# Rework of how each batch's own block of the adapter-by-labeler product is selected and transposed, with the bank order, counters and buffers that follow from it

A Trainium2 kernel in raw Bass, reviewed for correctness before it was run.

## The reference

~~~python
import numpy as np
import jax
import jax.numpy as jnp
def _softmax(x, axis=-1):
    return jax.nn.softmax(x, axis=axis)
def _gelu(x):
    return jax.nn.gelu(x, approximate=True)
def _silu(x):
    return jax.nn.silu(x)
def _sigmoid(x):
    return jax.nn.sigmoid(x)
def _layernorm(x, axis=-1, eps=1e-05):
    m = jnp.mean(x, axis=axis, keepdims=True)
    v = jnp.var(x, axis=axis, keepdims=True)
    return (x - m) / jnp.sqrt(v + eps)
def _scatter_add(tgt, idx, src, axis=0):
    return tgt.at[idx].add(src)
def _segment_sum(src, seg, n):
    return jax.ops.segment_sum(src, seg, n)
kernel_name = 'mk_cond_resid_d4_seqx_r8_1dbbbb'
def setup_inputs(seed: int=0):
    np.random.seed(seed)
    _w = jnp.asarray
    def _rec_inputs():
        import jax
        import jax.numpy as jnp
        _rk = jax.random.key(seed)
        x = -0.000125 + 0.9999 * jax.random.normal(jax.random.fold_in(_rk, 1), (8, 128, 512), jnp.float32)
        _lenS = 128 - jax.random.randint(jax.random.fold_in(_rk, 7), (8,), 0, max(1, 128 // 4) + 1, jnp.int32)
        _lenS2 = 128 - jax.random.randint(jax.random.fold_in(_rk, 8), (8,), 0, max(1, 128 // 4) + 1, jnp.int32)
        condB_codebook = -0.0625 + 0.715345 * jax.random.normal(jax.random.fold_in(_rk, 11), (8,), jnp.float32)
        itok_B_3_7 = jax.random.randint(jax.random.fold_in(_rk, 12), (8,), 3, 8, jnp.int32)
        itok_B_0_2 = jax.random.randint(jax.random.fold_in(_rk, 13), (8,), 0, 3, jnp.int32)
        itok_B_0_7 = jax.random.randint(jax.random.fold_in(_rk, 14), (8,), 0, 8, jnp.int32)
        return (x, condB_codebook, itok_B_3_7, itok_B_0_2, itok_B_0_7)
    x, condB_codebook, itok_B_3_7, itok_B_0_2, itok_B_0_7 = _rec_inputs()
    def _L0_cond_setup():
        import jax, jax.numpy as jnp
        import numpy as np
        GROUP = 128
        LORA_ALPHA = 32.0
        LORA_RANK = 64
        key = jax.random.key(seed)
        k1, k2, k3, k4 = jax.random.split(key, 4)
        O, I = (512, 512)
        x = jax.random.normal(k1, (4, 256, I), dtype=jnp.float32)
        weight = jax.random.normal(k2, (O, I), dtype=jnp.float32) * 0.02
        wg = weight.reshape(O, I // GROUP, GROUP)
        scale_log = jnp.log(jnp.clip(jnp.max(jnp.abs(wg), axis=2, keepdims=True), 1e-05))
        codebook = jnp.array([-1.0, -0.25, 0.0, 1.0], dtype=jnp.float32)
        lora_A = jax.random.normal(k3, (LORA_RANK, I), dtype=jnp.float32) * 0.02
        lora_B = jax.random.normal(k4, (O, LORA_RANK), dtype=jnp.float32) * 0.02
        return {'x': x, 'weight': weight, 'scale_log': scale_log, 'codebook': codebook, 'lora_A': lora_A, 'lora_B': lora_B}
    _L0_cond_all = _L0_cond_setup()
    _L0_cond_in = {k: v for k, v in _L0_cond_all.items() if k in ('weight', 'scale_log', 'lora_A', 'lora_B')}
    del _L0_cond_all
    def _L1_cond_setup():
        import jax, jax.numpy as jnp
        import numpy as np
        RANK = 16
        ALPHA = 16.0
        SCALING = ALPHA / RANK
        N_ADAPTERS = 8
        IN_F = 512
        OUT_F = 512
        BATCH = 4
        SEQ = 256
        key = jax.random.key(seed)
        kx, ka, kb, ki = jax.random.split(key, 4)
        x = jax.random.normal(kx, (BATCH, SEQ, IN_F), dtype=jnp.float32)
        A = jax.random.normal(ka, (N_ADAPTERS, OUT_F, RANK), dtype=jnp.float32) * 0.02
        B = jax.random.normal(kb, (N_ADAPTERS, RANK, IN_F), dtype=jnp.float32) * 0.02
        adapter_ids = jax.random.randint(ki, (BATCH,), 0, N_ADAPTERS, dtype=jnp.int32)
        return {'x': x, 'A': A, 'B': B, 'adapter_ids': adapter_ids}
    _L1_cond_all = _L1_cond_setup()
    _L1_cond_in = {k: v for k, v in _L1_cond_all.items() if k in ('A', 'B')}
    del _L1_cond_all
    def _L2_cond_setup():
        import jax, jax.numpy as jnp
        import numpy as np
        B, S, D_IN, D_OUT = (4, 256, 512, 512)
        R, NUM_LABELERS = (32, 5)
        LORA_SCALING = 16 / 32
        key = jax.random.key(seed)
        k1, k2, k3, k4, k5 = jax.random.split(key, 5)
        x = jax.random.normal(k1, (B, S, D_IN), dtype=jnp.float32)
        labeler_index = jax.random.randint(k2, (B,), 0, NUM_LABELERS, dtype=jnp.int64)
        W = jax.random.normal(k3, (D_OUT, D_IN), dtype=jnp.float32) * 0.02
        lora_A = jax.random.normal(k4, (NUM_LABELERS, D_IN, R), dtype=jnp.float32) * 0.02
        lora_B_w = jax.random.normal(k5, (D_OUT, R), dtype=jnp.float32) * 0.02
        return {'x': x, 'labeler_index': labeler_index, 'W': W, 'lora_A': lora_A, 'lora_B_w': lora_B_w}
    _L2_cond_all = _L2_cond_setup()
    _L2_cond_in = {k: v for k, v in _L2_cond_all.items() if k in ('W', 'lora_A', 'lora_B_w')}
    del _L2_cond_all
    def _L3_cond_setup():
        import jax, jax.numpy as jnp
        import numpy as np
        TOP_K = 2
        LANG_BIAS = 5.0
        SCALING = 32.0 / 16.0
        LANGUAGE_PAD_ID = -1
        key = jax.random.key(seed)
        ks = jax.random.split(key, 6)
        B, T, D, O, E, R = (4, 256, 512, 512, 8, 16)
        x = jax.random.normal(ks[0], (B, T, D), dtype=jnp.float32)
        language_ids = jax.random.randint(ks[1], (B,), 0, E).astype(jnp.int64)
        W = jax.random.normal(ks[2], (O, D), dtype=jnp.float32) * (1.0 / np.sqrt(D))
        Wr = jax.random.normal(ks[3], (E, D), dtype=jnp.float32) * (1.0 / np.sqrt(D))
        A = jax.random.normal(ks[4], (E, R, D), dtype=jnp.float32) * (1.0 / np.sqrt(D))
        Bm = jax.random.normal(ks[5], (O, R), dtype=jnp.float32) * 0.0
        Bm = jnp.broadcast_to(Bm, (E, O, R)) + jax.random.normal(ks[5], (E, O, R), dtype=jnp.float32) * 0.02
        return {'x': x, 'language_ids': language_ids, 'W': W, 'Wr': Wr, 'A': A, 'B': Bm}
    _L3_cond_all = _L3_cond_setup()
    _L3_cond_in = {k: v for k, v in _L3_cond_all.items() if k in ('W', 'Wr', 'A', 'B')}
    del _L3_cond_all
    return {'x': x, 'condB_codebook': condB_codebook, 'itok_B_3_7': itok_B_3_7, 'itok_B_0_2': itok_B_0_2, 'itok_B_0_7': itok_B_0_7, 'L0_cond_weight': _L0_cond_in['weight'], 'L0_cond_scale_log': _L0_cond_in['scale_log'], 'L0_cond_lora_A': _L0_cond_in['lora_A'], 'L0_cond_lora_B': _L0_cond_in['lora_B'], 'L1_cond_A': _L1_cond_in['A'], 'L1_cond_B': _L1_cond_in['B'], 'L2_cond_W': _L2_cond_in['W'], 'L2_cond_lora_A': _L2_cond_in['lora_A'], 'L2_cond_lora_B_w': _L2_cond_in['lora_B_w'], 'L3_cond_W': _L3_cond_in['W'], 'L3_cond_Wr': _L3_cond_in['Wr'], 'L3_cond_A': _L3_cond_in['A'], 'L3_cond_B': _L3_cond_in['B']}
def reference(x, condB_codebook, itok_B_3_7, itok_B_0_2, itok_B_0_7, L0_cond_weight, L0_cond_scale_log, L0_cond_lora_A, L0_cond_lora_B, L1_cond_A, L1_cond_B, L2_cond_W, L2_cond_lora_A, L2_cond_lora_B_w, L3_cond_W, L3_cond_Wr, L3_cond_A, L3_cond_B):
    import jax
    import jax.numpy as jnp
    def _L0_cond_ref(x, weight, scale_log, codebook, lora_A, lora_B):
        import jax, jax.numpy as jnp
        import numpy as np
        GROUP = 128
        LORA_ALPHA = 32.0
        LORA_RANK = 64
        O, I = weight.shape
        lora_delta = lora_B @ lora_A * (LORA_ALPHA / LORA_RANK)
        cb = codebook / jnp.clip(jnp.max(jnp.abs(codebook)), 1e-08)
        scale = jnp.exp(scale_log)
        wg = (weight + lora_delta).reshape(O, I // GROUP, GROUP)
        normalized = wg / scale
        thresholds = (cb[:-1] + cb[1:]) * 0.5
        idx = jnp.searchsorted(thresholds, normalized, side='left')
        quantized = cb[idx]
        w = jax.lax.stop_gradient(quantized - normalized) + normalized
        w_q = (w * scale).reshape(O, I)
        w_eff = w_q + lora_delta
        return x @ w_eff.T
    def _L1_cond_ref(x, A, B, adapter_ids):
        import jax, jax.numpy as jnp
        import numpy as np
        RANK = 16
        ALPHA = 16.0
        SCALING = ALPHA / RANK
        N_ADAPTERS = 8
        IN_F = 512
        OUT_F = 512
        BATCH = 4
        SEQ = 256
        B_sel = B[adapter_ids]
        A_sel = A[adapter_ids]
        Bx = jnp.einsum('bni,bri->bnr', x, B_sel)
        out = jnp.einsum('bnr,bor->bno', Bx, A_sel)
        return out * SCALING
    def _L2_cond_ref(x, labeler_index, W, lora_A, lora_B_w):
        import jax, jax.numpy as jnp
        import numpy as np
        B, S, D_IN, D_OUT = (4, 256, 512, 512)
        R, NUM_LABELERS = (32, 5)
        LORA_SCALING = 16 / 32
        base = jnp.einsum('bsi,oi->bso', x, W)
        labelers_A = lora_A[labeler_index]
        low = jnp.einsum('bsi,bir->bsr', x, labelers_A)
        delta = jnp.einsum('bsr,or->bso', low, lora_B_w) * LORA_SCALING
        return base + delta
    def _L3_cond_ref(x, language_ids, W, Wr, A, B):
        import jax, jax.numpy as jnp
        import numpy as np
        TOP_K = 2
        LANG_BIAS = 5.0
        SCALING = 32.0 / 16.0
        LANGUAGE_PAD_ID = -1
        base = jnp.einsum('btd,od->bto', x, W)
        E = Wr.shape[0]
        logits = jnp.einsum('btd,ed->bte', x.astype(jnp.float32), Wr.astype(jnp.float32))
        expert_targets = language_ids
        valid = expert_targets >= 0
        tgt = jnp.where(valid, expert_targets, 0)
        bias = jax.nn.one_hot(tgt, E, dtype=logits.dtype) * LANG_BIAS
        bias = jnp.where(valid[:, None], bias, 0.0)
        logits = logits + bias[:, None, :]
        topw, topi = jax.lax.top_k(logits, TOP_K)
        weights = jax.nn.softmax(topw, axis=-1)
        gates = jnp.sum(jax.nn.one_hot(topi, E, dtype=weights.dtype) * weights[..., None], axis=-2)
        gates = gates.astype(x.dtype)
        h = jnp.einsum('btd,erd->bter', x, A)
        lora_out = jnp.einsum('bter,bte,eor->bto', h, gates, B)
        return base + SCALING * lora_out
    x = x + _L0_cond_ref(x, L0_cond_weight, L0_cond_scale_log, condB_codebook, L0_cond_lora_A, L0_cond_lora_B)
    x = x + _L1_cond_ref(x, L1_cond_A, L1_cond_B, itok_B_3_7)
    x = x + _L2_cond_ref(x, itok_B_0_2, L2_cond_W, L2_cond_lora_A, L2_cond_lora_B_w)
    x = x + _L3_cond_ref(x, itok_B_0_7, L3_cond_W, L3_cond_Wr, L3_cond_A, L3_cond_B)
    return x
_drawn_inputs = setup_inputs
def setup_inputs(seed=0):
    import zlib
    import numpy as np
    out = dict(_drawn_inputs(seed))
    spreads = {}
    factors = {'L2_cond_lora_A': 2.829, 'L2_cond_lora_B_w': 2.823, 'L3_cond_Wr': 3.993}
    for name, (base, spread) in spreads.items():
        noise = np.random.default_rng([zlib.crc32(name.encode()), seed]).standard_normal(out[name].shape)
        drawn = base * np.exp(spread * noise) if base else spread * noise
        out[name] = jnp.asarray(drawn.astype(out[name].dtype))
    for name, factor in factors.items():
        out[name] = (out[name] * factor).astype(out[name].dtype)
    return out
~~~

## The kernel before

This version passed the check below.

Parts that the change does not touch are left out, as marked.

~~~python
from contextlib import ExitStack
import concourse.bass as bass
from concourse import mybir
F32 = mybir.dt.float32
F32R = mybir.dt.float32r
I32 = mybir.dt.int32
U32 = mybir.dt.uint32
ALU = mybir.AluOpType
ACT = mybir.ActivationFunctionType
AX = mybir.AxisListType
P = 128
HI, LO = 0, 1
PASSES = ((HI, HI), (HI, LO), (LO, HI))
def layer_chain(nc, x, codebook, adapter_id, labeler_id, language_id, W0, scale_log, LA0, LB0, A1, B1, W2, L2, R2,
                W3, Wr, A3, B3, out):
    NB, T, D = x.shape
    KT = D // P
    G = KT
    RL0 = LA0.shape[0]
    RA = A1.shape[2]
    RB = L2.shape[2]
    E, RE = A3.shape[0], A3.shape[1]
    NC = E + E * RE
    V = RB + RA
    QW = D + NC
    RW = QW + NB * V
    QP = QW // 2
    RP = RW // 3
    XW = QW + D
    SW = 2 * NC
    NCB = codebook.shape[0]
    assert (T, D, NC, V, RB * KT, NCB, E) == (P, 512, 136, 48, P, 8, 8) and RW % 3 == 0
    LORA0_SCALE, L2_SCALE, L3_SCALE, LANG_BIAS = 0.5, 0.5, 2.0, 5.0
    LO_ROW = 64
    VW = LO_ROW + V
    NS, NOUT = 3, 3
    WARM_UPS, WARM_AGAIN = 13, 15
    ctx = ExitStack()
    with ctx:
        at = [(nc.sbuf_base + 63) // 64 * 64]
        def put(name, shape, dt, offset):
            return nc.alloc_sbuf_tensor_at(name, shape, dt, offset=offset)
        def sb(name, shape, dt=F32):
            n = 4
            for s in shape[1:]:
# ... lines 46 to 53 left out
        x_a, _ = sb("x_first_half", [P, NB // 2, D])
        x_b = put("x_second_half", [P, NB // 2, D], F32, w3_at)
        early_at = at[0]
        lb, _ = sb("lb", [P, KT, RL0])
        la, _ = sb("la", [RL0, D])
        la_s, _ = sb("la_split", [RL0, 2, D], F32R)
        lbt_s, _ = sb("lbt_split", [RL0, 2, D], F32R)
        a3, _ = sb("a3", [P, D])
        b1, _ = sb("b1", [P, D])
        l2, _ = sb("l2", [P, KT, NB, RB])
        early_end = at[0]
        r2, _ = sb("r2", [P, KT, RB])
        b3, _ = sb("b3", [P, KT, E, RE])
        xt, xt_at = sb("xt_split", [P, 2, NB, KT, T], F32R)
        kb = D * 4
        r2_s = put("r2_split", [P, 2, KT, RB], F32R, xt_at + kb)
        a1 = put("a1", [P, KT, NB, RA], F32, xt_at + 3 * kb)
        a1_s = put("a1_split", [P, 2, KT, P], F32R, xt_at + 4 * kb)
        wr = put("wr", [E, D], F32, xt_at + 8 * kb)
        al_kept = put("al_kept", [P, NB, RB], F32, xt_at + 6 * kb)
        al_own = put("al_own", [P, RB], F32, xt_at + 7 * kb)
        al_s = put("al_split", [RB, 2, P], F32R, xt_at + 7 * kb + RB * 4)
        w0_s, _ = sb("w0_split", [P, 2, KT, D], F32R)
        pc, _ = sb("p3c_w2_then_r", [P, 2, KT, XW], F32R)
        qc, _ = sb("qc_split", [P, 2, KT, RW], F32R)
        b3t, _ = sb("b3t_split", [P, 2, D], F32R)
        t1 = put("t1_split", [P, 2, QW], F32R, w2_at)
        t2, _ = sb("t2_split", [RB, 2, QW], F32R)
        s_hi = put("s_hi", [VW, NS, QW], F32R, early_at)
        s_lo = put("s_lo", [V, NS, QW], F32R, early_at + NS * QW * 4)
        assert early_end - early_at >= 2 * NS * QW * 4, (early_end - early_at)
        outs = put("out_rows", [P, NOUT, D], F32, w0_at)
        ld, _ = sb("ld", [P, KT, D])
        nrm, _ = sb("normalized", [P, G, KT, P])
        acc, acc_at = sb("level_sum", [P, 2, KT, P])
        bia, _ = sb("level_biased", [P, 2, KT, P])
        ident, _ = sb("ident", [P, P])
        diag, _ = sb("diag", [P, NB, RB])
        iota_i, _ = sb("iota_i", [P, E], I32)
        iota, _ = sb("iota", [P, E])
        ids_a, _ = sb("ids_adapter", [1, NB], I32)
        ids_l, _ = sb("ids_labeler", [1, NB], I32)
        lang_i, _ = sb("lang_i", [P, NB], I32)
        lang, _ = sb("lang", [P, NB])
        lbias, _ = sb("lang_bias", [P, NB, E])
        cb, _ = sb("cb", [P, NCB])
        cbn, _ = sb("cbn", [P, NCB])
        thr, _ = sb("thr", [P, NCB])
        step, _ = sb("step", [P, NCB])
        tiny, _ = sb("tiny", [P, 4])
        slog, _ = sb("slog", [P, KT, G])
        scale, _ = sb("scale", [P, KT, G])
        rscale, _ = sb("rscale", [P, KT, G])
        vn = put("v_rows", [P, 2, P], F32R, acc_at)
        vt = put("v_cols", [P, 2, T], F32R, acc_at + 2 * P * 4)
        lg, _ = sb("logits", [P, E])
        top, _ = sb("top", [P, 8])
# ... lines 111 to 113 left out
        gate, _ = sb("gate", [P, 3, E])
        hg = put("h_gated", [P, 2, E * RE], F32, acc_at + 4 * P * 4)
        hgt = put("hgt_split", [P, 2, T], F32R, acc_at + 6 * P * 4)
        ps = ctx.enter_context(nc.psum_tensor("ps", [P, 8, 512], F32))
        def sem(name):
            return ctx.enter_context(nc.semaphore(name))
        ld_ids, ld_lang, ld_cb, ld_scale, ld_lb, ld_la = (
            sem(f"loaded_{n}") for n in ("ids", "lang", "cb", "scale", "lb", "la"))
        ld_w3 = [sem(f"loaded_w3_{i}") for i in range(2)]
        ld_w2 = [sem(f"loaded_w2_{i}") for i in range(2)]
        ld_w0 = [sem(f"loaded_w0_{i}") for i in range(2)]
        ld_wr, ld_a3, ld_b3, ld_r2, ld_b1, ld_l2, ld_a1 = (
            sem(f"loaded_{n}") for n in ("wr", "a3", "b3", "r2", "b1", "l2", "a1"))
        ld_x = [sem(f"loaded_x_{i}") for i in range(2)]
        s_loaded = [sem(f"s_loaded_{i}") for i in range(NS)]
        stored = [sem(f"stored_{i}") for i in range(NOUT)]
        made = sem("constants_made")
        s_zeroed = sem("s_rows_zeroed")
        eye3, eye2 = sem("w3_plus_identity"), sem("w2_plus_identity")
        shifted, eye_ld = sem("w0_plus_ld"), sem("ld_plus_identity")
        diag_made = sem("diag_made")
        w2_hi, w2_low = sem("w2_hi"), sem("w2_lo")
        la_hi, la_lo = sem("la_hi"), sem("la_lo")
        a1_hi, a1_lo = sem("a1_hi"), sem("a1_lo")
        l2_hi, l2_lo = sem("l2_hi"), sem("l2_lo")
        r2_hi, r2_lo = sem("r2_hi"), sem("r2_lo")
        al_kept_own = sem("al_own")
        filled, high, low = sem("bank_filled"), sem("bank_high"), sem("bank_low")
        exped, dve_chain = sem("scale_exp"), sem("dve_chain")
        rs_ready, q_n0 = sem("rscale_ready"), sem("quant_first_normal")
        q_n, q_sum, q_bias, q_err, q_fin = (sem(f"quant_{n}") for n in ("normal", "sum", "bias", "err", "fin"))
        w0_hi, w0_lo = sem("w0_hi"), sem("w0_lo")
        small_done, v_hi, v_lo, vt_up, vt_copied, z_small, z_main = (
            sem(n) for n in ("small_done", "v_hi", "v_lo", "v_turned", "v_copied", "z_small", "z_main"))
        gap_ready, exp_done, hg_ready, hgt_up, hgt_hi, hgt_lo, main_done, out_copied = (
            sem(n) for n in ("gap_ready", "exp_done", "hg_ready", "hg_turned", "hgt_hi", "hgt_lo", "main_done",
                             "out_copied"))
        USES = (["lbt"] + [f"p3_{i}" for i in range(KT)] + ["c0", "c1"] + [f"ld{i}" for i in range(KT)] + ["t2a", "t2b"]
                + [f"qc{i}{h}" for i in range(KT) for h in "ab"]
                + ["al", "b1t", "b3t", "alt", "t1a", "t1b"] + [f"r{g}{c}" for g in range(G // 2) for c in range(3)]
                + [f"x{b}" for b in range(NB)] + [f"r{g}{c}" for g in range(G // 2, G) for c in range(3)])
        AT = {n: i for i, n in enumerate(USES)}
        NO_LOW = [f"ld{i}" for i in range(KT)]
        HIGHS = {n: len([m for m in USES[:i + 1] if m != "al"]) for i, n in enumerate(USES)}
        LOWS = {n: len([m for m in USES[:i + 1] if m not in NO_LOW]) for i, n in enumerate(USES)}
        def bank(name):
            return ps[:, AT[name] % 8]
        def place(name):
            u = ps[:, AT[name] % 8]
            if name == "lbt":
                return u[0:RL0, :], lbt_s[:, :, :], LORA0_SCALE
            if name[0] == "c":
                j = 2 * int(name[1])
                return (u[:, 0:2 * NC].rearrange("p (k n) -> p k n", k=2), pc[:, :, j:j + 2, D:QW], 1.0)
            if name.startswith("p3"):
                return u, pc[:, :, int(name[3]), 0:D], 1.0
            if name.startswith("qc"):
                h = "ab".index(name[3])
                return u[:, 0:QP], qc[:, :, int(name[2]), h * QP:(h + 1) * QP], 1.0
            if name[0] == "x":
                return u.rearrange("p (k t) -> p k t", k=KT), xt[:, :, int(name[1])], 1.0
            if name == "b1t":
                return u.rearrange("p (k b r) -> p k b r", k=KT, b=NB), own_cols[:, :, :, :, RB:V], 1.0
            if name == "alt":
                return u[0:RB, 0:P], al_s[:, :, :], 1.0
            if name == "b3t":
                return u, b3t[:, :, :], L3_SCALE
            if name[0] == "t":
                h = "ab".index(name[2])
                if name[1] == "1":
                    return u[:, 0:QP], t1[:, :, h * QP:(h + 1) * QP], 1.0
                return u[0:RB, 0:QP], t2[:, :, h * QP:(h + 1) * QP], L2_SCALE
            if name[0] == "r":
                c = int(name[2])
                return u[:, 0:RP], pc[:, :, int(name[1]), c * RP:(c + 1) * RP], 1.0
            raise KeyError(name)
        after = [(len(USES) + i) % 8 for i in range(8)]
        MAIN, SMALL, VT_BANK, HGT_BANK = after[0:2] + after[5:6], after[2:4], after[6], after[7]
        BESIDE = [[["qc0a", "qc0b"], ["qc1a"], ["qc1b"], ["qc2a"], ["qc2b"], ["qc3a"], ["qc3b"]],
                  [["al"], ["b1t"], ["b3t", "alt"], ["t1a"], ["t1b"], ["r00"], ["r01"]]]
        own_cols = qc[:, :, :, QW:RW].rearrange("p s k (b n) -> p s k b n", n=V)
        l2_cols = own_cols[:, :, :, :, 0:RB]
        def main_parts(b):
            if b < NB - 1:
                return [(MAIN[b % 3], 0, D)]
            return [(MAIN[b % 3], 0, D // 2), (MAIN[(b + 1) % 3], D // 2, D)]
        def rows(w):
            return w.rearrange("(k p) n -> p k n", p=P)
        block = ctx.enter_context(nc.Block())
        @block.sync
        def _(sp):
            sp.dma_start(cb[:], codebook.partition_broadcast(P)).then_inc(ld_cb, 16)
            sp.dma_start(lb[:], rows(LB0)).then_inc(ld_lb, 16)
            sp.dma_start(la[:], LA0).then_inc(ld_la, 16)
            for i in range(2):
# ... lines 209 to 233 left out
            sp.dma_start(x_a[:], x[0:NB // 2].rearrange("b t d -> t b d")).then_inc(ld_x[0], 16)
            sp.wait_ge(filled, AT[f"p3_{KT - 1}"] + 1)
            sp.dma_start(x_b[:], x[NB // 2:NB].rearrange("b t d -> t b d")).then_inc(ld_x[1], 16)
            sp.dma_start(lang_i[:], language_id.partition_broadcast(P)).then_inc(ld_lang, 16)
            sp.wait_ge(low, LOWS["b1t"])
            for s in range(NS):
                for dst, half in ((s_hi[0:RB, s], HI), (s_hi[LO_ROW:LO_ROW + RB, s], HI), (s_lo[0:RB, s], LO)):
                    sp.dma_start(dst.bitcast(F32), t2[0:RB, half].bitcast(F32)).then_inc(s_loaded[s], 16)
            sp.wait_ge(low, LOWS["t1b"])
            sp.wait_ge(s_zeroed, 1)
            for b in range(NB + NOUT):
                if b < NB:
                    if b >= NS:
                        sp.wait_ge(z_main, b - NS + 1)
                    s = b % NS
                    for dst, half in ((s_hi[RB:V, s], HI), (s_hi[LO_ROW + RB:VW, s], HI), (s_lo[RB:V, s], LO)):
                        sp.dma_start(dst.bitcast(F32), t1[b * RA:(b + 1) * RA, half].bitcast(F32)).then_inc(s_loaded[s], 16)
                o = b - NOUT
                if o >= 0:
                    for i, (_, a, e) in enumerate(main_parts(o)):
                        sp.wait_ge(out_copied, o + 1 + i)
                        sp.dma_start(out[o, :, a:e], outs[:, o % NOUT, a:e]).then_inc(stored[o % NOUT], 16)
            for s in range(NOUT):
                sp.wait_ge(stored[s], 16 * sum(len(main_parts(b)) for b in range(s, NB, NOUT)))
        @block.gpsimd
        def _(pool):
            pool.memset(ident[:], 0.0).then_inc(made, 1)
            pool.wait_ge(made, 1)
            pool.affine_select(out=ident[:], in_=ident[:], compare_op=ALU.not_equal, fill=1.0, base=0,
                               pattern=[[-1, P]], channel_multiplier=1).then_inc(made, 1)
            pool.wait_ge(made, 2)
            for k in range(KT):
                if k % 2 == 0:
                    pool.wait_ge(ld_w3[k // 2], 16)
                pool.tensor_tensor(w3[:, k, k * P:(k + 1) * P], w3[:, k, k * P:(k + 1) * P], ident[:], ALU.add)\
                    .then_inc(eye3, 1)
            pool.iota(iota_i[:], [[1, E]], base=0, channel_multiplier=0).then_inc(diag_made, 1)
            pool.memset(diag[:], 1.0).then_inc(diag_made, 1)
            pool.wait_ge(diag_made, 2)
            pool.affine_select(out=diag[:], in_=diag[:], compare_op=ALU.is_ge, fill=0.0, base=RA - 1,
                               pattern=[[RA, NB], [0, RB]], channel_multiplier=-1).then_inc(diag_made, 1)
            pool.wait_ge(diag_made, 3)
            pool.affine_select(out=diag[:], in_=diag[:], compare_op=ALU.is_ge, fill=0.0, base=0,
                               pattern=[[-RA, NB], [0, RB]], channel_multiplier=1).then_inc(diag_made, 1)
            for k in range(KT):
                if k % 2 == 0:
                    pool.wait_ge(ld_w2[k // 2], 16)
                pool.tensor_tensor(w2[:, k, k * P:(k + 1) * P], w2[:, k, k * P:(k + 1) * P], ident[:], ALU.add)\
                    .then_inc(eye2, 1)
            for k in range(KT):
                pool.wait_ge(w2_hi, k + 1)
                pool.tensor_tensor(pc[:, LO, k, QW:XW], w2[:, k], pc[:, HI, k, QW:XW].bitcast(F32), ALU.subtract)\
                    .then_inc(w2_low, 1)
            pool.wait_ge(rs_ready, 1)
            pool.wait_ge(shifted, KT)
            for g in range(1, G):
                pool.tensor_tensor(nrm[:, g], w0[:, :, g * P:(g + 1) * P],
                                   rscale[:, :, g:g + 1].to_broadcast([P, KT, P]), ALU.mult).then_inc(q_n, 1)
            def add_back(g):
                cols = w0[:, :, g * P:(g + 1) * P]
                pool.wait_ge(q_err, g + 1)
                pool.tensor_tensor(cols, cols, nrm[:, g], ALU.add).then_inc(q_fin, 1)
            def finish(g):
                cols = w0[:, :, g * P:(g + 1) * P]
                pool.wait_ge(q_fin, 3 * g + 1)
                pool.tensor_tensor(cols, cols, scale[:, :, g:g + 1].to_broadcast([P, KT, P]), ALU.mult)\
                    .then_inc(q_fin, 1)
                pool.wait_ge(q_fin, 3 * g + 2)
                if g == 0:
                    pool.wait_ge(eye_ld, KT)
                pool.tensor_tensor(cols, cols, ld[:, :, g * P:(g + 1) * P], ALU.add).then_inc(q_fin, 1)
            def w0_low(g):
                pool.wait_ge(w0_hi, g + 1)
# ... lines 307 to 318 left out
                               a1_s[:, HI].rearrange("p k n -> p (k n)").bitcast(F32), ALU.subtract)\
                .then_inc(a1_lo, 1)
            for g in (0, 2):
                add_back(g)
                finish(g)
                add_back(g + 1)
                w0_low(g)
                finish(g + 1)
                w0_low(g + 1)
            pool.wait_ge(low, LOWS["b1t"])
            pool.wait_ge(w0_lo, G)
            pool.memset(s_hi[RB:LO_ROW].bitcast(F32), 0.0).then_inc(s_zeroed, 1)
        @block.scalar
        def _(act):
            def hi_of(name):
                if name == "al":
                    return
                act.wait_ge(filled, AT[name] + 1)
                if name in NO_LOW:
                    act.activation(ld[:, int(name[2])], bank(name), ACT.Copy).then_inc(high, 1)
                else:
                    src, dst, by = place(name)
                    act.activation(dst[:, HI], src, ACT.Copy, scale=by).then_inc(high, 1)
            def add_step(pair, s):
                for par in range(2):
                    act.wait_ge(q_sum, 14 * pair + 2 * s + par + 1)
                    act.activation(bia[:, par], acc[:, par], ACT.Identity, bias=step[:, 5 - s:6 - s])\
                        .then_inc(q_bias, 1)
            def w0_high(g):
                act.wait_ge(q_fin, 3 * g + 3)
                act.activation(w0_s[:, HI, :, g * P:(g + 1) * P], w0[:, :, g * P:(g + 1) * P], ACT.Copy)\
                    .then_inc(w0_hi, 1)
            act.wait_ge(ld_la, 16)
            act.activation(la_s[:, HI], la[:], ACT.Copy).then_inc(la_hi, 1)
            for n in USES[:AT["c0"]]:
                hi_of(n)
            act.wait_ge(ld_r2, 16)
            act.activation(r2_s[:, HI], r2[:], ACT.Copy).then_inc(r2_hi, 1)
            hi_of("c0")
            hi_of("c1")
            for k in range(KT):
                act.wait_ge(eye2, k + 1)
                act.activation(pc[:, HI, k, QW:XW], w2[:, k], ACT.Copy).then_inc(w2_hi, 1)
                hi_of(f"ld{k}")
                if k == 1:
# ... lines 364 to 367 left out
            act.wait_ge(ld_l2, 16 * NB)
            act.activation(l2_cols[:, HI], l2[:], ACT.Copy).then_inc(l2_hi, 1)
            for pair in range(2):
                for s in range(7):
# ... lines 372 to 387 left out
            def v_high(b):
                act.wait_ge(small_done, b + 1)
                if b >= 2:
                    act.wait_ge(vt_up, b - 1)
                act.activation(vn[:, b % 2, 0:V], ps[:, SMALL[b % 2], SW - V:SW], ACT.Copy).then_inc(v_hi, 1)
            def v_turned(b):
                act.wait_ge(vt_up, b + 1)
                if b >= 2:
                    act.wait_ge(z_main, b - 1)
                act.activation(vt[0:VW, b % 2], ps[0:VW, VT_BANK, 0:T], ACT.Copy).then_inc(vt_copied, 1)
            def gate_exp(b):
                act.wait_ge(gap_ready, b + 1)
                act.activation(gw[:, 1:2], gw[:, 0:1], ACT.Exp).then_inc(exp_done, 1)
            def hgt_high(b):
                act.wait_ge(hgt_up, b + 1)
                if b >= 1:
                    act.wait_ge(main_done, b)
                act.activation(hgt[:, HI], ps[:, HGT_BANK, 0:T], ACT.Copy).then_inc(hgt_hi, 1)
            def out_copy(b):
                if b >= NOUT:
                    act.wait_ge(stored[b % NOUT], 16 * (b // NOUT))
                for i, (bk, a, e) in enumerate(main_parts(b)):
                    act.wait_ge(main_done, b + 1 + i)
                    act.activation(outs[:, b % NOUT, a:e], ps[:, bk, 0:e - a], ACT.Copy).then_inc(out_copied, 1)
            v_high(0)
            v_high(1)
# ... lines 414 to 423 left out
                    v_high(b + 1)
                hgt_high(b)
                if b + 1 < NB:
                    v_turned(b + 1)
            out_copy(NB - 1)
        @block.vector
        def _(dve):
            chain = [0]
            def link(ins):
                chain[0] += 1
                ins.then_inc(dve_chain, 1)
                dve.wait_ge(dve_chain, chain[0])
            def lo_of(name):
                if name in NO_LOW:
                    return
                if name == "al":
                    dve.wait_ge(filled, AT[name] + 1)
                    dve.wait_ge(diag_made, 4)
                    dve.tensor_tensor(al_kept[:], bank(name)[:, 0:NB * RB].rearrange("p (b r) -> p b r", b=NB), diag[:],
                                      ALU.mult).then_inc(low, 1)
                    dve.wait_ge(low, LOWS[name])
                    dve.tensor_reduce(al_own[:], al_kept[:].rearrange("p b r -> p r b"), AX.X, ALU.add)\
                        .then_inc(al_kept_own, 1)
                    return
                dve.wait_ge(high, HIGHS[name])
                src, dst, by = place(name)
                hi = dst[:, HI].bitcast(F32)
                if by == 1.0:
                    dve.tensor_tensor(dst[:, LO], src, hi, ALU.subtract).then_inc(low, 1)
                else:
                    dve.scalar_tensor_tensor(dst[:, LO], src, by, hi, ALU.mult, ALU.subtract).then_inc(low, 1)
            dve.wait_ge(ld_cb, 16)
            link(dve.tensor_reduce(tiny[:, 0:1], cb[:], AX.X, ALU.max))
            link(dve.tensor_reduce(tiny[:, 1:2], cb[:], AX.X, ALU.min))
            link(dve.tensor_scalar(tiny[:, 1:2], tiny[:, 1:2], -1.0, 1e-8, ALU.mult, ALU.max))
            link(dve.tensor_tensor(tiny[:, 0:1], tiny[:, 0:1], tiny[:, 1:2], ALU.max))
            link(dve.reciprocal(tiny[:, 2:3], tiny[:, 0:1]))
            link(dve.tensor_scalar(cbn[:], cb[:], tiny[:, 2:3], None, ALU.mult))
            link(dve.tensor_tensor(thr[:, 0:7], cbn[:, 0:7], cbn[:, 1:8], ALU.add))
            link(dve.tensor_scalar(thr[:, 0:7], thr[:, 0:7], 0.5, None, ALU.mult))
            link(dve.tensor_tensor(step[:, 0:7], cbn[:, 1:8], cbn[:, 0:7], ALU.subtract))
            dve.wait_ge(la_hi, 1)
# ... lines 466 to 484 left out
            for k in range(KT):
                if k % 2 == 0:
                    dve.wait_ge(ld_w0[k // 2], 16)
                dve.wait_ge(high, HIGHS[f"ld{k}"])
                dve.tensor_tensor(w0[:, k], w0[:, k], ld[:, k], ALU.add).then_inc(shifted, 1)
            def level(pair, s):
                i = 6 - s
                for par in range(2):
                    n = nrm[:, 2 * pair + par].rearrange("p k n -> p (k n)")
                    a = acc[:, par].rearrange("p k n -> p (k n)")
                    if s == 0:
                        dve.wait_ge(*((q_n, 2 * pair + par) if pair + par else (q_n0, 1)))
                        if pair:
                            dve.wait_ge(q_err, par + 1)
                        dve.tensor_scalar(a, n, thr[:, i:i + 1], step[:, i:i + 1], ALU.is_gt, ALU.mult)\
                            .then_inc(q_sum, 1)
                    else:
                        dve.wait_ge(q_bias, 12 * pair + 2 * (s - 1) + par + 1)
                        b = bia[:, par].rearrange("p k n -> p (k n)")
                        dve.scalar_tensor_tensor(a, n, thr[:, i:i + 1], b, ALU.is_gt, ALU.mult).then_inc(q_sum, 1)
            def error_of(pair):
                for par in range(2):
                    g = 2 * pair + par
                    dve.wait_ge(q_sum, 14 * pair + 12 + par + 1)
                    dve.scalar_tensor_tensor(w0[:, :, g * P:(g + 1) * P], acc[:, par], cbn[:, 0:1], nrm[:, g],
                                             ALU.add, ALU.subtract).then_inc(q_err, 1)
            late = ["t2a", "t2b"]
            for pair in range(2):
                if pair == 0:
                    dve.wait_ge(shifted, KT)
                    dve.tensor_tensor(nrm[:, 0], w0[:, :, 0:P], rscale[:, :, 0:1].to_broadcast([P, KT, P]), ALU.mult)\
                        .then_inc(q_n0, 1)
                for s in range(7):
                    level(pair, s)
                    for n in late:
                        lo_of(n)
                    late = BESIDE[pair][s]
                error_of(pair)
            for n in late:
                lo_of(n)
            dve.wait_ge(q_err, G)
            link(dve.memset(vn[:].bitcast(F32), 0.0))
            dve.wait_ge(ld_lang, 16)
            dve.wait_ge(diag_made, 1)
            link(dve.tensor_copy(lang[:], lang_i[:]))
            link(dve.tensor_copy(iota[:], iota_i[:]))
            link(dve.tensor_tensor(lbias[:], iota[:, None, :].to_broadcast([P, NB, E]),
                                   lang[:, :, None].to_broadcast([P, NB, E]), ALU.is_equal))
            link(dve.tensor_scalar(lbias[:], lbias[:], LANG_BIAS, None, ALU.mult))
            for n in USES[AT["r02"]:]:
                lo_of(n)
            def v_low(b):
                dve.wait_ge(v_hi, b + 1)
                dve.tensor_tensor(vn[:, b % 2, LO_ROW:VW], ps[:, SMALL[b % 2], SW - V:SW],
                                  vn[:, b % 2, 0:V].bitcast(F32), ALU.subtract).then_inc(v_lo, 1)
            def hgt_low(b):
                dve.wait_ge(hgt_hi, b + 1)
                dve.tensor_tensor(hgt[:, LO], ps[:, HGT_BANK, 0:T], hgt[:, HI].bitcast(F32), ALU.subtract)\
                    .then_inc(hgt_lo, 1)
            def gates(b):
                small = ps[:, SMALL[b % 2], 0:NC]
                dve.wait_ge(z_small, b + 1)
                link(dve.tensor_tensor(lg[:], small[:, 0:E], lbias[:, b], ALU.add))
                link(dve.max(top[:], lg[:]))
                dve.tensor_tensor(gw[:, 0:1], top[:, 1:2], top[:, 0:1], ALU.subtract).then_inc(gap_ready, 1)
# ... lines 550 to 560 left out
                dve.tensor_tensor(hg[:, b % 2].rearrange("p (e r) -> p e r", e=E),
                                  small[:, E:NC].rearrange("p (e r) -> p e r", e=E),
                                  gate[:, 2, :, None].to_broadcast([P, E, RE]), ALU.mult).then_inc(hg_ready, 1)
            v_low(0)
            v_low(1)
# ... lines 566 to 571 left out
        def _(pe):
            def use(name):
                if AT[name] >= 8:
                    before = USES[AT[name] - 8]
                    if before in NO_LOW:
                        pe.wait_ge(high, HIGHS[before])
                    else:
                        pe.wait_ge(low, LOWS[before])
            def split(name):
                pe.wait_ge(low, LOWS[name])
            def product(dst, terms, first=True, last=True):
                n = 0
                for lhs, rhs in terms:
# ... lines 585 to 594 left out
            for k in range(KT):
                mm = pe.transpose(bank("lbt")[0:RL0, k * P:(k + 1) * P], lb[:, k], ident[:])
            mm.then_inc(filled, 1)
            for k in range(WARM_AGAIN):
                pe.transpose(bank("c1")[:, 0:P], ident[:], ident[:])
            for half in range(2):
                pe.wait_ge(ld_w3[half], 16)
                for m in range(KT):
# ... lines 603 to 607 left out
                    if half:
                        mm.then_inc(filled, 1)
            pe.wait_ge(ld_wr, 16)
            pe.wait_ge(ld_a3, 16)
            for j in range(2):
                use(f"c{j}")
                for i in range(2):
                    k = 2 * j + i
                    pe.transpose(bank(f"c{j}")[:, i * NC:i * NC + E], wr[:, k * P:(k + 1) * P], ident[0:E, 0:E])
                    mm = pe.transpose(bank(f"c{j}")[:, i * NC + E:(i + 1) * NC], a3[:, k * P:(k + 1) * P], ident[:])
                mm.then_inc(filled, 1)
            def w2_cols(m, i):
                return lambda s: pc[:, s, m, QW + i * P:QW + (i + 1) * P]
# ... lines 621 to 624 left out
            def ld_block(k):
                use(f"ld{k}")
                product(bank(f"ld{k}"), [(lambda s: lbt_s[:, s, k * P:(k + 1) * P], lambda s: la_s[:, s])])\
                    .then_inc(filled, 1)
            split("lbt")
            pe.wait_ge(la_lo, 1)
# ... lines 631 to 633 left out
            for h in range(2):
# ... lines 635 to 637 left out
                product(bank(name)[0:RB, 0:QP], [(lambda s, m=m: r2_s[:, s, m], p3c(m, h)) for m in range(KT)])\
                    .then_inc(filled, 1)
            def qc_block(i, h):
                name = f"qc{i}" + "ab"[h]
                use(name)
                for m in range(KT):
                    if i == h == 0:
                        pe.wait_ge(w2_low, m + 1)
                    mm = product(bank(name)[:, 0:QP], [(w2_cols(m, i), p3c(m, h))], m == 0, m == KT - 1)
                mm.then_inc(filled, 1)
            for i in range(KT):
                qc_block(i, 0)
                qc_block(i, 1)
            use("al")
            pe.wait_ge(l2_lo, 1)
            pe.wait_ge(a1_lo, 1)
            product(bank("al")[:, 0:NB * RB], [(lambda s, k=k: a1_s[:, s, k], lambda s, k=k: l2_cols[:, s, k])
                                               for k in range(KT)]).then_inc(filled, 1)
            use("b1t")
            pe.wait_ge(ld_b1, 16 * NB)
            for k in range(KT):
                mm = pe.transpose(bank("b1t")[:, k * P:(k + 1) * P], b1[:, k * P:(k + 1) * P], ident[:])
            mm.then_inc(filled, 1)
            use("b3t")
            pe.wait_ge(ld_b3, 16 * KT)
            for k in range(KT):
                mm = pe.transpose(bank("b3t")[:, k * P:(k + 1) * P], b3[:, k].rearrange("p e r -> p (e r)"), ident[:])
            mm.then_inc(filled, 1)
            use("alt")
            pe.wait_ge(al_kept_own, 1)
            pe.transpose(bank("alt")[0:RB, 0:P], al_own[:], ident[:]).then_inc(filled, 1)
            for h in range(2):
                a, b = h * QP, (h + 1) * QP
                use("t1" + "ab"[h])
                split("qc3" + "ab"[h])
                product(bank("t1" + "ab"[h])[:, 0:QP],
                        [(lambda s, m=m: a1_s[:, s, m], qcv(m, a, b)) for m in range(KT)], last=False)
            split("t2b")
            split("alt")
            for h in range(2):
                a, b = h * QP, (h + 1) * QP
                product(bank("t1" + "ab"[h])[:, 0:QP],
                        [(lambda s: al_s[:, s], lambda s, a=a, b=b: t2[:, s, a:b])],
                        first=False).then_inc(filled, 1)
            def r_block(g):
                pe.wait_ge(w0_lo, g + 1)
                for c in range(3):
                    use(f"r{g}{c}")
                    if g == 0 and c == 1:
                        split("b1t")
                    product(bank(f"r{g}{c}")[:, 0:RP],
                            [(lambda s, m=m: w0_s[:, s, m, g * P:(g + 1) * P], qcv(m, c * RP, (c + 1) * RP))
                             for m in range(KT)]).then_inc(filled, 1)
            r_block(0)
            r_block(1)
            for b in range(NB):
# ... lines 694 to 697 left out
                for k in range(KT):
                    mm = pe.transpose(bank(f"x{b}")[:, k * P:(k + 1) * P], src[:, b % 4, k * P:(k + 1) * P], ident[:])
                mm.then_inc(filled, 1)
            r_block(2)
            r_block(3)
# ... lines 703 to 706 left out
            def small(b, ks):
# ... lines 708 to 713 left out
                if KT - 1 in ks:
                    mm.then_inc(small_done, 1)
            def main(b, ks):
                if b >= 3 and 0 in ks:
                    pe.wait_ge(out_copied, b - 3 + len(main_parts(b)))
                for bk, a, e in main_parts(b):
                    for k in ks:
# ... lines 721 to 723 left out
            def turn_v(b):
# ... lines 725 to 727 left out
                pe.transpose(ps[0:VW, VT_BANK, 0:T].bitcast(F32), vn[:, b % 2, 0:VW].bitcast(F32), ident[:])\
                    .then_inc(vt_up, 1)
            def add_v(b, dst, a, e, stop):
                s = b % NS
                pe.matmul(dst, vt[0:VW, b % 2], s_hi[:, s, a:e], start=False, stop=False, skip_group_check=True)
                return pe.matmul(dst, vt[0:V, b % 2], s_lo[:, s, a:e], start=False, stop=stop,
                                 skip_group_check=True)
            def add_v_small(b):
                pe.wait_ge(vt_copied, b + 1)
                pe.wait_ge(s_loaded[b % NS], 48 * (b // NS + 2))
                add_v(b, ps[:, SMALL[b % 2], 0:NC], D, QW, True).then_inc(z_small, 1)
            def add_v_main(b):
                for bk, a, e in main_parts(b):
                    mm = add_v(b, ps[:, bk, 0:e - a], a, e, False)
                mm.then_inc(z_main, 1)
            def turn_hg(b):
                pe.wait_ge(hg_ready, b + 1)
                if b >= 1:
                    pe.wait_ge(hgt_lo, b)
                pe.transpose(ps[:, HGT_BANK, 0:T], hg[:, b % 2], ident[:]).then_inc(hgt_up, 1)
            def add_experts(b):
                pe.wait_ge(hgt_lo, b + 1)
                for bk, a, e in main_parts(b):
                    for n, (u, w) in enumerate(PASSES):
                        mm = pe.matmul(ps[:, bk, 0:e - a], hgt[:, u], b3t[:, w, a:e], start=False, stop=(n == 2),
                                       skip_group_check=True)
                    mm.then_inc(main_done, 1)
            split(f"r{G - 2}2")
            small(0, range(KT - 1))
# ... lines 757 to 804 left out
_INS = ["x", "condB_codebook", "itok_B_3_7", "itok_B_0_2", "itok_B_0_7", "L0_cond_weight", "L0_cond_scale_log",
        "L0_cond_lora_A", "L0_cond_lora_B", "L1_cond_A", "L1_cond_B", "L2_cond_W", "L2_cond_lora_A",
        "L2_cond_lora_B_w", "L3_cond_W", "L3_cond_Wr", "L3_cond_A", "L3_cond_B"]
def kernel(**inputs):
# ... lines 809 to 813 left out
    for name in _INS:
        a = np.ascontiguousarray(inputs[name])
        arrays[f"in_{name}"] = a
        args.append(nc.dram_tensor(f"in_{name}", a.shape, mybir.dt.from_np(a.dtype), kind="ExternalInput").ap())
    out = nc.dram_tensor("out_dram", inputs["x"].shape, F32, kind="ExternalOutput").ap()
# ... lines 819 to 822 left out
~~~

## The change

The product of the adapter and labeler factors yields every batch pair, but only each batch's own 16 rows are needed. The old code masked the product with a block-diagonal tensor, reduced it on VectorE and transposed the result. The new code has ScalarE copy the whole product to SBUF, and eight small identity matmuls pick each own block and transpose it straight into the `alt` bank. This drops the mask, its GpSimd set-up and two VectorE operations, and moves `alt` ahead of `b3t`.

~~~diff
--- before.py
+++ after.py
@@ -69,11 +69,10 @@
         r2_s = put("r2_split", [P, 2, KT, RB], F32R, xt_at + kb)
         a1 = put("a1", [P, KT, NB, RA], F32, xt_at + 3 * kb)
         a1_s = put("a1_split", [P, 2, KT, P], F32R, xt_at + 4 * kb)
         wr = put("wr", [E, D], F32, xt_at + 8 * kb)
-        al_kept = put("al_kept", [P, NB, RB], F32, xt_at + 6 * kb)
-        al_own = put("al_own", [P, RB], F32, xt_at + 7 * kb)
-        al_s = put("al_split", [RB, 2, P], F32R, xt_at + 7 * kb + RB * 4)
+        al = put("al", [P, NB, RB], F32, xt_at + 6 * kb)
+        al_s = put("al_split", [RB, 2, P], F32R, xt_at + 7 * kb)
         w0_s, _ = sb("w0_split", [P, 2, KT, D], F32R)
         pc, _ = sb("p3c_w2_then_r", [P, 2, KT, XW], F32R)
         qc, _ = sb("qc_split", [P, 2, KT, RW], F32R)
         b3t, _ = sb("b3t_split", [P, 2, D], F32R)
@@ -87,9 +86,8 @@
         nrm, _ = sb("normalized", [P, G, KT, P])
         acc, acc_at = sb("level_sum", [P, 2, KT, P])
         bia, _ = sb("level_biased", [P, 2, KT, P])
         ident, _ = sb("ident", [P, P])
-        diag, _ = sb("diag", [P, NB, RB])
         iota_i, _ = sb("iota_i", [P, E], I32)
         iota, _ = sb("iota", [P, E])
         ids_a, _ = sb("ids_adapter", [1, NB], I32)
         ids_l, _ = sb("ids_labeler", [1, NB], I32)
@@ -130,15 +128,14 @@
         made = sem("constants_made")
         s_zeroed = sem("s_rows_zeroed")
         eye3, eye2 = sem("w3_plus_identity"), sem("w2_plus_identity")
         shifted, eye_ld = sem("w0_plus_ld"), sem("ld_plus_identity")
-        diag_made = sem("diag_made")
+        counted = sem("iota_made")
         w2_hi, w2_low = sem("w2_hi"), sem("w2_lo")
         la_hi, la_lo = sem("la_hi"), sem("la_lo")
         a1_hi, a1_lo = sem("a1_hi"), sem("a1_lo")
         l2_hi, l2_lo = sem("l2_hi"), sem("l2_lo")
         r2_hi, r2_lo = sem("r2_hi"), sem("r2_lo")
-        al_kept_own = sem("al_own")
         filled, high, low = sem("bank_filled"), sem("bank_high"), sem("bank_low")
         exped, dve_chain = sem("scale_exp"), sem("dve_chain")
         rs_ready, q_n0 = sem("rscale_ready"), sem("quant_first_normal")
         q_n, q_sum, q_bias, q_err, q_fin = (sem(f"quant_{n}") for n in ("normal", "sum", "bias", "err", "fin"))
@@ -149,13 +146,13 @@
             sem(n) for n in ("gap_ready", "exp_done", "hg_ready", "hg_turned", "hgt_hi", "hgt_lo", "main_done",
                              "out_copied"))
         USES = (["lbt"] + [f"p3_{i}" for i in range(KT)] + ["c0", "c1"] + [f"ld{i}" for i in range(KT)] + ["t2a", "t2b"]
                 + [f"qc{i}{h}" for i in range(KT) for h in "ab"]
-                + ["al", "b1t", "b3t", "alt", "t1a", "t1b"] + [f"r{g}{c}" for g in range(G // 2) for c in range(3)]
+                + ["al", "b1t", "alt", "b3t", "t1a", "t1b"] + [f"r{g}{c}" for g in range(G // 2) for c in range(3)]
                 + [f"x{b}" for b in range(NB)] + [f"r{g}{c}" for g in range(G // 2, G) for c in range(3)])
         AT = {n: i for i, n in enumerate(USES)}
-        NO_LOW = [f"ld{i}" for i in range(KT)]
-        HIGHS = {n: len([m for m in USES[:i + 1] if m != "al"]) for i, n in enumerate(USES)}
+        NO_LOW = [f"ld{i}" for i in range(KT)] + ["al"]
+        HIGHS = {n: i + 1 for i, n in enumerate(USES)}
         LOWS = {n: len([m for m in USES[:i + 1] if m not in NO_LOW]) for i, n in enumerate(USES)}
         def bank(name):
             return ps[:, AT[name] % 8]
         def place(name):
@@ -188,10 +185,10 @@
                 return u[:, 0:RP], pc[:, :, int(name[1]), c * RP:(c + 1) * RP], 1.0
             raise KeyError(name)
         after = [(len(USES) + i) % 8 for i in range(8)]
         MAIN, SMALL, VT_BANK, HGT_BANK = after[0:2] + after[5:6], after[2:4], after[6], after[7]
-        BESIDE = [[["qc0a", "qc0b"], ["qc1a"], ["qc1b"], ["qc2a"], ["qc2b"], ["qc3a"], ["qc3b"]],
-                  [["al"], ["b1t"], ["b3t", "alt"], ["t1a"], ["t1b"], ["r00"], ["r01"]]]
+        BESIDE = [[["qc0a", "qc0b"], ["qc1a"], ["qc1b"], ["qc2a"], ["qc2b"], ["qc3a"], ["qc3b", "al"]],
+                  [["b1t"], ["alt"], ["b3t"], ["t1a"], ["t1b"], ["r00"], ["r01"]]]
         own_cols = qc[:, :, :, QW:RW].rearrange("p s k (b n) -> p s k b n", n=V)
         l2_cols = own_cols[:, :, :, :, 0:RB]
         def main_parts(b):
             if b < NB - 1:
@@ -266,16 +263,9 @@
                 if k % 2 == 0:
                     pool.wait_ge(ld_w3[k // 2], 16)
                 pool.tensor_tensor(w3[:, k, k * P:(k + 1) * P], w3[:, k, k * P:(k + 1) * P], ident[:], ALU.add)\
                     .then_inc(eye3, 1)
-            pool.iota(iota_i[:], [[1, E]], base=0, channel_multiplier=0).then_inc(diag_made, 1)
-            pool.memset(diag[:], 1.0).then_inc(diag_made, 1)
-            pool.wait_ge(diag_made, 2)
-            pool.affine_select(out=diag[:], in_=diag[:], compare_op=ALU.is_ge, fill=0.0, base=RA - 1,
-                               pattern=[[RA, NB], [0, RB]], channel_multiplier=-1).then_inc(diag_made, 1)
-            pool.wait_ge(diag_made, 3)
-            pool.affine_select(out=diag[:], in_=diag[:], compare_op=ALU.is_ge, fill=0.0, base=0,
-                               pattern=[[-RA, NB], [0, RB]], channel_multiplier=1).then_inc(diag_made, 1)
+            pool.iota(iota_i[:], [[1, E]], base=0, channel_multiplier=0).then_inc(counted, 1)
             for k in range(KT):
                 if k % 2 == 0:
                     pool.wait_ge(ld_w2[k // 2], 16)
                 pool.tensor_tensor(w2[:, k, k * P:(k + 1) * P], w2[:, k, k * P:(k + 1) * P], ident[:], ALU.add)\
@@ -330,13 +320,12 @@
             pool.memset(s_hi[RB:LO_ROW].bitcast(F32), 0.0).then_inc(s_zeroed, 1)
         @block.scalar
         def _(act):
             def hi_of(name):
-                if name == "al":
-                    return
                 act.wait_ge(filled, AT[name] + 1)
                 if name in NO_LOW:
-                    act.activation(ld[:, int(name[2])], bank(name), ACT.Copy).then_inc(high, 1)
+                    dst = al[:].rearrange("p b r -> p (b r)") if name == "al" else ld[:, int(name[2])]
+                    act.activation(dst, bank(name)[:, 0:dst.shape[1]], ACT.Copy).then_inc(high, 1)
                 else:
                     src, dst, by = place(name)
                     act.activation(dst[:, HI], src, ACT.Copy, scale=by).then_inc(high, 1)
             def add_step(pair, s):
@@ -435,17 +424,8 @@
                 dve.wait_ge(dve_chain, chain[0])
             def lo_of(name):
                 if name in NO_LOW:
                     return
-                if name == "al":
-                    dve.wait_ge(filled, AT[name] + 1)
-                    dve.wait_ge(diag_made, 4)
-                    dve.tensor_tensor(al_kept[:], bank(name)[:, 0:NB * RB].rearrange("p (b r) -> p b r", b=NB), diag[:],
-                                      ALU.mult).then_inc(low, 1)
-                    dve.wait_ge(low, LOWS[name])
-                    dve.tensor_reduce(al_own[:], al_kept[:].rearrange("p b r -> p r b"), AX.X, ALU.add)\
-                        .then_inc(al_kept_own, 1)
-                    return
                 dve.wait_ge(high, HIGHS[name])
                 src, dst, by = place(name)
                 hi = dst[:, HI].bitcast(F32)
                 if by == 1.0:
@@ -524,9 +504,9 @@
                 lo_of(n)
             dve.wait_ge(q_err, G)
             link(dve.memset(vn[:].bitcast(F32), 0.0))
             dve.wait_ge(ld_lang, 16)
-            dve.wait_ge(diag_made, 1)
+            dve.wait_ge(counted, 1)
             link(dve.tensor_copy(lang[:], lang_i[:]))
             link(dve.tensor_copy(iota[:], iota_i[:]))
             link(dve.tensor_tensor(lbias[:], iota[:, None, :].to_broadcast([P, NB, E]),
                                    lang[:, :, None].to_broadcast([P, NB, E]), ALU.is_equal))
@@ -657,16 +637,20 @@
             pe.wait_ge(ld_b1, 16 * NB)
             for k in range(KT):
                 mm = pe.transpose(bank("b1t")[:, k * P:(k + 1) * P], b1[:, k * P:(k + 1) * P], ident[:])
             mm.then_inc(filled, 1)
+            use("alt")
+            pe.wait_ge(high, HIGHS["al"])
+            for b in range(NB):
+                r0 = b * RA // RB * RB
+                mm = pe.matmul(bank("alt")[0:RB, b * RA:(b + 1) * RA], al[r0:r0 + RB, b],
+                               ident[r0:r0 + RB, b * RA:(b + 1) * RA], start=True, stop=True)
+            mm.then_inc(filled, 1)
             use("b3t")
             pe.wait_ge(ld_b3, 16 * KT)
             for k in range(KT):
                 mm = pe.transpose(bank("b3t")[:, k * P:(k + 1) * P], b3[:, k].rearrange("p e r -> p (e r)"), ident[:])
             mm.then_inc(filled, 1)
-            use("alt")
-            pe.wait_ge(al_kept_own, 1)
-            pe.transpose(bank("alt")[0:RB, 0:P], al_own[:], ident[:]).then_inc(filled, 1)
             for h in range(2):
                 a, b = h * QP, (h + 1) * QP
                 use("t1" + "ab"[h])
                 split("qc3" + "ab"[h])
~~~

## The check

The check is the build for the chip, then a run in the instruction-level simulator with its race detector on. The run must end, and the outputs must be finite and agree with the reference within bounds. The ways it can end:

A. it passes
B. a data race: two accesses to the same memory (SBUF, PSUM or DRAM) that nothing orders, a PSUM bank conflict among them
C. a semaphore race: a wait that different increments can meet, or an increment or clear that is not ordered with a wait and can change what the wait sees
D. deadlock or hang: instructions wait on each other for ever, whether the build finds the cycle, the simulator stops, or the run times out
E. NaN or inf turns up in an output or on the way
F. wrong values: finite, but they differ from the reference by more than the check allows
G. a read of memory that was never written or still holds another tile's data, or an access out of bounds
H. the build refuses the kernel: no space, an operand or instruction that the hardware rules do not allow, or a check of the builder such as low-precision accumulation
I. the chip stops the program with an error

## The review, before the run

**Selection arithmetic.** `r0 = b * RA // RB * RB` gives 0, 0, 32, 32, 64, 64, 96, 96. Rows `b*16..b*16+15` always lie inside `r0..r0+31`. The identity slice therefore yields `alt[r, b*16+j] = al[b*16+j, b, r]`, the same value as mask, sum and transpose. The eight 16-column outputs cover all 128 columns that `place("alt")` reads. Shapes are [32,32] by [32,16] into [32,16], all fp32, and the zeros multiply finite data.

**Counters.** `al` is now in `NO_LOW`, ScalarE raises `high` for it, and VectorE no longer raises `low`. So `HIGHS = i + 1` and the shortened `LOWS` agree with the increments. `HIGHS["al"]` is 22 and `LOWS["alt"]` is 19. `BESIDE` flattens to `USES` order: qc3b, al, b1t, alt, b3t, t1a.

**Banks.** `al` is use 21 (bank 5), `alt` 23 (bank 7) and `b3t` 24 (bank 0). `r02` (29) reuses bank 5 and waits on `high` through `use`. `r11` and `r12` wait on the `low` of `alt` and `b3t`. Each is safe against the other engines.

**SBUF.** `al` occupies 1 KiB at `xt_at + 6*kb` and `al_s` 1 KiB at `7*kb`. `a1_s` ends at `6*kb` and `wr` begins at `8*kb`. The later x6 and x7 writes wait on `filled`, which PE raises after its `alt` and `t1` reads. PE reads `al` only after `pe.wait_ge(high, HIGHS["al"])`.

**Early region.** The sync engine still overwrites `b1` and `l2` only after `low >= LOWS["b1t"]`. That implies the b1t transposes finished, and they follow the `al` product, which waited on `l2_lo` and `a1_lo`.

**Deadlock.** ScalarE now waits for the `al` bank in pair 0, step 6. That needs `a1_lo` from GpSimd, issued before its first `add_back`, and hence `a1_hi` from ScalarE. The `a1_hi` line is not shown. It already had to precede `hi_of("b1t")`, so the exposed window is narrow. ScalarE raises `high` to 22 before it waits for `alt`, so there is no cycle there.

**iota.** One `counted` increment meets `dve.wait_ge(counted, 1)`.

**PSUM accumulation.** Each new matmul has `start=True, stop=True` on its own columns. Clearing written-bits leaves data intact, so nothing is lost.

**Least trusted place: the eight matmuls in `alt`.** Their operands start at partitions 0, 32, 64 and 96 with K=32, so they occupy four different PE row tiles. All of them write partitions 0:32 of bank 7, which is one bank and one quadrant.

The Trainium skill (TensorE page) says MATMULs on different row tiles overlap, starting about 4 ns apart. The PSUM page says different row tiles may not write one bank at the same time and software must synchronise them. It reports PSUM_COLLISION for one bank × quadrant at four or more fp32 columns. Here each matmul writes 16 columns.

The row tile changes between b=1 and b=2, b=3 and b=4, and b=5 and b=6. Nothing waits at those points: the only increment is the final `mm.then_inc(filled, 1)`. Disjoint columns do not help, because the conflict is per bank × quadrant.

The visible earlier code never did this. Its short-K matmuls, such as `vt[0:V]`, `al_s` and `wr`, all start at row 0 and overlap the row groups of their neighbours. Using all 128 rows, `al[:, b]` against `ident[:, b*RA:(b+1)*RA]`, would give the same answer without row tiles.

Two doubts remain. The race detector may treat all PE instructions as serial, in which case the version passes. The builder may also refuse an operand start at partition 96, though the skill lists it as legal.

Chances: A 38%, B 41%, C 1%, D 4%, E 1%, F 2%, G 1%, H 10%, I 2%.

Forecast: B

## The result

The version failed with a data race.

~~~text
PsumBankConflict: PSUM bank conflict (core 0): PE WRITE(ps) and the earlier PE WRITE(ps) both use PSUM bank 7, partitions 0-31, and nothing orders them: the earlier instruction is PE instruction #206 and engine PE is only synchronized with PE instructions through #200. PSUM collision: two Tensor Engine matmuls from different row tiles (stationary operands at SBUF partitions 0 and 32, tiling mode 32x32) write the same PSUM bank quadrant (partitions 0-31 and 0-31) without ordering. The PE array runs different row tiles of one tiling mode concurrently; on trn2 this is NRT error 1004 (PSUM_COLLISION) at 4 or more fp32 columns per matmul and silently wrong sums at 1-2 columns. Order the two with a semaphore wait, or put them on different banks. (neuron-cc's scheduler fences such pairs, in a pass concourse does not run; Tile serializes the accesses to each PSUM bank.)
Prior Instruction I-1483 :  PE Matmult out=[dt.float32@ps_set+3600:[[4096, 32], [1, 16]]] in=[dt.float32@ident_83_set+16:[[128, 32], [1, 16]], dt.float32@al_68_set+32:[[256, 32], [1, 32]]] start_tensor_calc=True stop_tensor_calc=True tile_size=(32, 32) tile_position=(0, 0) 
Current Instruction I-1484 :  PE Matmult out=[dt.float32@ps_set+3616:[[4096, 32], [1, 16]]] in=[dt.float32@ident_83_set+4128:[[128, 32], [1, 16]], dt.float32@al_68_set+8256:[[256, 32], [1, 32]]] start_tensor_calc=True stop_tensor_calc=True tile_size=(32, 32) tile_position=(32, 0) 
~~~

## The repair

A later version passed the same check. Against the failing version:

~~~diff
--- before.py
+++ after.py
@@ -635,21 +635,20 @@
                                                for k in range(KT)]).then_inc(filled, 1)
             use("b1t")
             pe.wait_ge(ld_b1, 16 * NB)
             for k in range(KT):
                 mm = pe.transpose(bank("b1t")[:, k * P:(k + 1) * P], b1[:, k * P:(k + 1) * P], ident[:])
             mm.then_inc(filled, 1)
             use("alt")
             pe.wait_ge(high, HIGHS["al"])
             for b in range(NB):
-                r0 = b * RA // RB * RB
-                mm = pe.matmul(bank("alt")[0:RB, b * RA:(b + 1) * RA], al[r0:r0 + RB, b],
-                               ident[r0:r0 + RB, b * RA:(b + 1) * RA], start=True, stop=True)
+                mm = pe.matmul(bank("alt")[0:RB, b * RA:(b + 1) * RA], al[:, b], ident[:, b * RA:(b + 1) * RA],
+                               start=True, stop=True)
             mm.then_inc(filled, 1)
             use("b3t")
             pe.wait_ge(ld_b3, 16 * KT)
             for k in range(KT):
                 mm = pe.transpose(bank("b3t")[:, k * P:(k + 1) * P], b3[:, k].rearrange("p e r -> p (e r)"), ident[:])
             mm.then_inc(filled, 1)
             for h in range(2):
                 a, b = h * QP, (h + 1) * QP
                 use("t1" + "ab"[h])
~~~

## Why

The fault is in the new `alt` loop. It slices its operands with `r0 = b * RA // RB * RB` and issues `pe.matmul(bank("alt")[0:RB, b * RA:(b + 1) * RA], al[r0:r0 + RB, b],` against `ident[r0:r0 + RB, b * RA:(b + 1) * RA]`. With `RA` 16 and `RB` 32, `r0` is 0, 0, 32, 32, 64, 64, 96, 96 over the eight trips.

Each matmul therefore contracts over 32 rows, and its start partition selects the row tile of the array. All eight write `bank("alt")[0:RB, ...]`. `alt` is use 23, so that is bank 7, partitions 0-31.

The tool's operands can be counted back to trips.

- Bank 7 starts at element 7 × 512 = 3584.
- The prior instruction writes `ps_set+3600`, column 16, which is b=1. Its stationary operand is `al_68_set+32`, partition 0.
- The current one writes `ps_set+3616`, column 32, which is b=2. Its stationary operand is `al_68_set+8256`, and 8256 = 32 × 256 + 64, so partition 32.

The printed positions agree: `tile_position=(0, 0)` and `tile_position=(32, 0)`. The trips b=0 and b=1 share a row tile, so b=1 to b=2 is the first change of tile, and there the checker stops.

Nothing orders the two. The loop's only increment is the closing `mm.then_inc(filled, 1)`, and no wait stands inside it. The last waits before it are `use("alt")`, which waits on the low half of `qc1a`, and `pe.wait_ge(high, HIGHS["al"])`.

The second reaches back through ScalarE's copy to the end of the `al` product, but not to the matmuls of the loop itself. If the tool numbers only matmuls and transposes, #200 is the last `al` matmul, #201 to #204 the `b1t` transposes, #205 is b=0 and #206 is b=1. That numbering is inferred.

Disjoint columns do not help, since the message names the bank quadrant as the unit.

The repair changes the two operands to `al[:, b]` and `ident[:, b * RA:(b + 1) * RA]`. Each matmul now contracts over all 128 partitions, so it spans every row group and there are no separate row tiles left to run side by side.

The result is unchanged. Column `b*16+j` of `ident` is one only at partition `b*16+j`, so the output is still `al[b*16+j, b, r]`. The added rows contribute zeros times values that ScalarE's copy of the whole 256-column product has written.

This is a cure, not a silenced check: the concurrency the tool objects to is gone. The whole repair is that one statement and the removal of the `r0` line. The bank order, `HIGHS`, `LOWS`, `NO_LOW`, `BESIDE`, the removed mask, the `counted` semaphore and the `al` buffer stay as they are in the failing version, and with them the repaired version passed.

The tool shows only the first pair. The changes at b=3 to b=4 and b=5 to b=6 have the same form, but no run shows them reported. Semaphore waits between the tiles, or different banks, are the other remedies the message offers; not run.

## On a chip

It would very likely do harm on a chip. The Trainium skill's PSUM page reports, as measured on trn2, that two TensorE writes from different row tiles of one tiling mode into one bank and quadrant raise error 1004 at four or more fp32 columns, and these matmuls write 16. This exact sequence was not run on a chip, so whether its pairs overlap in time there is not shown.

## The review in hindsight

The forecast was right, and so was the cause. The deciding step was to stop treating `r0` as plain index arithmetic and read it as a choice of row tile: "they occupy four different PE row tiles. All of them write partitions 0:32 of bank 7, which is one bank and one quadrant." The review then looked for an ordering point between trips, found only the last `mm.then_inc(filled, 1)`, and named b=1 to b=2 as the first crossing. The tool reported exactly that pair. It also gave the full-height operands that the repair uses.

The lead over a pass was thin, 41% to 38%, because the review left open whether the race detector treats PE instructions as serial. Nothing in the code could settle that. The doubt about a start at partition 96 did not matter in the run shown, since the check got as far as the race detector.

## What to carry to other kernels

When a change slices matmul operands to fewer partitions, list the start partition of each stationary operand and the bank and quadrant of each output. Different row tiles of one tiling mode that write one bank quadrant need an ordering wait or an explicit drain between them, or different banks, even on one engine and in disjoint columns. Where the rest of a selection matrix is zero and the data is written and finite, using all 128 rows removes the row tiles and gives the same result.
